# A change to a kernel

A Trainium2 kernel in raw Bass. Each change is traced through the code before it is run; then its result is given, and at the end why.

## The inputs

From the reference program:

~~~python
kernel_name = 'mk_lm_tower_d2_tok_ids4096_r4_f92cc0'
~~~

The reference program's inputs, by name, type and shape:

~~~text
x: int32 [8, 512]
L0_tok_embed_table: float32 [8000, 1024]
L0_tok_W1: float32 [4, 128, 256]
L0_tok_b1: float32 [4, 256]
L0_tok_W2: float32 [4, 256, 256]
L0_tok_b2: float32 [4, 256]
L0_tok_W3: float32 [4, 256, 1024]
L0_tok_b3: float32 [4, 1024]
L0_attn_bv_q: float32 [4, 256]
L0_attn_bv_k: float32 [4, 256]
L0_attn_bv_v: float32 [4, 256]
L0_ffn_base_W: float32 [1024, 1024]
L0_ffn_base_b: float32 [1024]
L0_ffn_router_W: float32 [15, 1024]
L0_ffn_router_b: float32 [15]
L0_ffn_A: float32 [8, 16, 1024]
L0_ffn_B: float32 [8, 1024, 16]
L0_ffn_expert_map: int32 [15]
L1_attn_w_down: float32 [128, 1024]
L1_attn_b_down: float32 [128]
L1_attn_w_up: float32 [1024, 128]
L1_attn_b_up: float32 [1024]
L1_attn_gate1: float32 []
L1_attn_hy_in_w: float32 [552, 128]
L1_attn_hy_conv_w: float32 [288, 1, 7]
L1_attn_hy_conv_b: float32 [288]
L1_attn_hy_dt_bias: float32 [4]
L1_attn_hy_A_log: float32 [4]
L1_attn_hy_D: float32 [4]
L1_attn_hy_fcD_w: float32 [4, 256]
L1_attn_hy_norm_w: float32 [256]
L1_attn_hy_out_w: float32 [128, 256]
L1_ffn_A: float32 [64, 16, 1024]
L1_ffn_B: float32 [64, 1024, 16]
L1_ffn_Wr: float32 [64, 1024]
~~~

## The kernel

This version passes the check below. Parts that the changes do not touch are left out, as marked.

~~~python
from contextlib import ExitStack
import numpy as np
import concourse.bass as bass
from concourse import mybir
F32 = mybir.dt.float32
F32R = mybir.dt.float32r
I32 = mybir.dt.int32
ACT = mybir.ActivationFunctionType
ALU = mybir.AluOpType
AX = mybir.AxisListType.X
ds = bass.ds
P = 128
B, T, D = 8, 512, 1024
TT = T // P
DC = D // P
N_TOK, CANVAS, E_POS, HID = 8000, 125, 4, 256
N_POS = CANVAS * E_POS
H, HD = 4, 256
HC = HD // P
NR, E0, R0 = 15, 8, 16
RA = NR + 1 + E0 * R0
DM, DIN, DST, NH, HDIM, DCONV = 128, 256, 16, 4, 64, 7
# ... lines 23 to 28 left out
NB = BF + NH
# ... lines 30 to 49 left out
        self.eng, self.sem, self.n = eng, sem, 0
# ... lines 51 to 57 left out
class Norm:
    def __init__(self, nc, ctx, name):
        sb = lambda n, s: ctx.enter_context(nc.sbuf_tensor(name + n, s, F32))
        self.stats, self.mean_var, self.var, self.rstd = sb("stats", [P, 2, 6]), sb("mv", [P, 2]), sb("var", [P, 1]), sb("rstd", [P, 1])
        self.scale, self.shift = sb("scale", [P, 1]), sb("shift", [P, 1])
        self.var_ready = ctx.enter_context(nc.semaphore(name + "var_ready"))
        self.rstd_ready = ctx.enter_context(nc.semaphore(name + "rstd_ready"))
    def rows(self, dve, chain, dst, src, n):
        dve.bn_stats(self.stats[:, 0, :], src[:, 0:D // 2])
        chain(dve.bn_stats(self.stats[:, 1, :], src[:, D // 2:D]))
        chain(dve.bn_aggr(self.mean_var[:], self.stats[:]))
        dve.tensor_scalar(self.var[:], self.mean_var[:, 1:2], EPS, None, ALU.add).then_inc(self.var_ready, 1)
        dve.wait_ge(self.rstd_ready, n + 1)
        return dve.tensor_scalar(dst, src, self.mean_var[:, 0:1], self.rstd[:, 0:1], ALU.subtract, ALU.mult)
    def with_residual(self, dve, chain, rows):
        dve.tensor_scalar(self.scale[:], self.rstd[:], 1.0, None, ALU.add)
        chain(dve.scalar_tensor_tensor(self.shift[:], self.mean_var[:, 0:1], -1.0, self.rstd[:], ALU.mult, ALU.mult))
        return dve.tensor_scalar(rows, rows, self.scale[:, 0:1], self.shift[:, 0:1], ALU.mult, ALU.add)
    def serve(self, pool, neg_half, n):
        pool.wait_ge(self.var_ready, n + 1)
        pool.tensor_tensor(self.rstd[:], self.var[:], neg_half[:], ALU.pow).then_inc(self.rstd_ready, 1)
def tables(nc, I, persist, W, scratch):
    ident, ids_emb, ids_pos = persist["ident"], persist["ids_emb"], persist["ids_pos"]
    baseH, baseL, qk, vb = W["baseH"], W["baseL"], W["qk"], W["vb"]
# ... lines 82 to 130 stand in the diff
            act.dma_start(W["lora_b"][:], I["lora_b"]).then_inc(const_ld, 16)
            act.dma_start(W["down"][:], I["w_down"].rearrange("(c p) n -> p c n", p=P)).then_inc(const_ld, 16)
            act.dma_start(W["b_down"][:], I["b_down"]).then_inc(const_ld, 16)
            act.dma_start(W["base_b"][:], I["base_b"].to_broadcast([P, D])).then_inc(const_ld, 16)
            act.dma_start(W["router_b"][:], I["router_b"].to_broadcast([P, NR])).then_inc(const_ld, 16)
            act.dma_start(W["emap_i"][:], I["expert_map"].to_broadcast([P, NR])).then_inc(const_ld, 16)
            for c in range(2):
# ... lines 138 to 155 stand in the diff
            pool.affine_select(out=ident[:], in_=ident[:], compare_op=ALU.not_equal, fill=1.0, base=0,
# ... lines 157 to 166 stand in the diff
            chain(dve.tensor_scalar(turns[:], turns[:], pos_in[:, 1:2], ROUND, ALU.add, ALU.add))
            chain(dve.tensor_scalar(turns[:], turns[:], -ROUND, None, ALU.add))
            chain(dve.scalar_tensor_tensor(ang[:], turns[:], -PI_A, ang[:], ALU.mult, ALU.add))
            chain(dve.scalar_tensor_tensor(ang[:], turns[:], -PI_B, ang[:], ALU.mult, ALU.add))
# ... lines 171 to 176 stand in the diff
            chain(dve.tensor_scalar(t2[:], idf[:], float(N_TOK + N_POS), None, ALU.is_ge))
            chain(dve.tensor_tensor(idf[:], idf[:], t0[:], ALU.add))
            chain(dve.tensor_scalar(t0[:], t1[:], -1.0, 1.0, ALU.mult, ALU.add))
            chain(dve.tensor_tensor(t0[:], t0[:], idf[:], ALU.mult))
# ... lines 181 to 205 stand in the diff
                dve.tensor_tensor(baseL[:, c, :], stage[:, c % 2, :], baseH[:, c, :].bitcast(F32),
# ... lines 207 to 229 stand in the diff
            for e in range(E0):
                last = dve.tensor_scalar(W["onehot"][:, e, :], W["emap"][:], float(e), None, ALU.is_equal)
            chain(last)
# ... lines 233 to 268 stand in the diff
        sb = lambda n, s, d=F32: ctx.enter_context(nc.sbuf_tensor(n, s, d))
# ... lines 270 to 276 stand in the diff
        room = nc.lookup_mloc(kT).addr
        x2HL = [nc.alloc_sbuf_tensor_at(f"x2_{k}", [P, DC, P], F32R, offset=room + k * D * 4) for k in range(4)]
        att = sb("att", [P, 2, TT, T])
        att_flat = att[:].rearrange("p a s t -> p (a s t)")
        x3 = [att_flat[:, k * D:(k + 1) * D] for k in range(2)]
        x3T = [att_flat[:, (2 + k) * D:(3 + k) * D].rearrange("p (c t) -> p c t", c=DC) for k in range(2)]
        xT_flat = xT[:].rearrange("p c t -> p (c t)")
        x2 = [xT_flat[:, k * D:(k + 1) * D] for k in range(2)]
        x2F = [xT_flat[:, (2 + k) * D:(3 + k) * D].rearrange("p (c t) -> p c t", c=DC) for k in range(2)]
        x2H, x2L = [x2HL[0][:], x2HL[2][:]], [x2HL[1][:], x2HL[3][:]]
        hres = sb("hres", [P, TT, D])
        hw, hwT = sb("hw", [P, E0 * R0]), sb("hwT", [P, P])
        lg, rep, ex, top = sb("lg", [P, NR]), sb("rep", [P, NR]), sb("ex", [P, NR]), sb("top", [P, 8])
        pr, w8 = sb("pr", [P, E0, NR]), sb("w8", [P, E0])
        nmax, esum, rinv = sb("nmax", [P, 1]), sb("esum", [P, 1]), sb("rinv", [P, 1])
        cur_emb, cur_pos = sb("cur_emb", [P, TT], I32), sb("cur_pos", [P, TT], I32)
        ps = lambda n, s: ctx.enter_context(nc.psum_tensor(n, s, F32))
        ptr = ps("ptr", [P, 2, 512])
# ... lines 295 to 301 stand in the diff
        ra_full, ra_free, nmax_ready, ex_ready = sem("ra_full"), sem("ra_free"), sem("nmax_ready"), sem("ex_ready")
        hw_ready, x3_ready, down_full, down_out = sem("hw_ready"), sem("x3_ready"), sem("down_full"), sem("down_out")
        res_ready, res_stored, vchain, h2_done = sem("res_ready"), sem("res_stored"), sem("vchain2"), sem("h2_done")
        out_half, x2F_ready = sem("out_half"), sem("x2F_ready")
        TRN = DC + 5 * TT
        block = ctx.enter_context(nc.Block())
        raw_ra, baseH, baseL, lora_b, down = W["raw_ra"], W["baseH"], W["baseL"], W["lora_b"], W["down"]
        @block.gpsimd
        def _(pool):
            neg_half = persist["neg_half"]
            def gather_tokens():
                for t in range(TT):
                    pool.indirect_dma_start(emb[:, t, :], None, I["embed"],
                                            bass.IndirectOffsetOnAxis(ap=cur_emb[:, t:t + 1], axis=0),
                                            bounds_check=N_TOK - 1, oob_is_err=False).then_inc(emb_part, 16)
            def gather_positions(i):
                pool.wait_ge(emb_part, i * 64 + 64)
                pool.sem_inc(gather_go, 1)
                for t in range(TT):
                    pool.indirect_dma_start(emb[:, t, :], None, scratch["pos"],
# ... lines 322 to 328 stand in the diff
            with pool.Fori(0, B) as b:
                norm.serve(pool, neg_half, b * NORMS + TT)
                pool.wait_ge(emb_used, b + 1)
                pool.sem_inc(gather_go, 1)
                pool.wait_ge(idx_ready, b + 2)
                pool.sem_inc(gather_go, 1)
                gather_tokens()
                norm.serve(pool, neg_half, b * NORMS + TT + 1)
                gather_positions(b + 1)
                for n in range(TT + 2, NORMS + TT):
                    norm.serve(pool, neg_half, b * NORMS + n)
        @block.sync
        def _(sp):
            with sp.Fori(0, B) as b:
                for t in range(TT):
                    sp.wait_ge(res_ready, b * TT + t + 1)
                    sp.dma_start(scratch["res"][ds(b, 1), t, :, :].rearrange("a p d -> (a p) d"),
# ... lines 346 to 348 left out
        def _(dve):
            chain = Chain(dve, vchain)
            def next_lists(i):
                dve.tensor_copy(cur_emb[:], persist["ids_emb"][:, ds(i * TT, TT)])
                dve.tensor_copy(cur_pos[:], persist["ids_pos"][:, ds(i * TT, TT)]).then_inc(idx_ready, 1)
            def norm1(i, t):
                if t == 0:
                    dve.wait_ge(emb_ready, i * 64 + 64)
                norm.rows(dve, chain, x1[:, t, :], emb[:, t, :], count()).then_inc(x1_ready, 1)
# ... lines 358 to 361 left out
            def scale_k(n0):
                for c in range(DC):
                    dve.wait_ge(tr_out, n0 + c + 3)
                    dve.tensor_scalar(kT[:, c, :], xT[:, c, :], W["qk"][:, c:c + 1], None, ALU.mult).then_inc(k_ready, 1)
# ... lines 366 to 370 left out
            with dve.Fori(0, B) as b:
                done[:] = [b * NORMS + TT, 0]
                next_lists(b + 1)
                def mask(h):
                    for s in range(TT):
                        dve.wait_ge(sc_sig, b * H * TT + h * TT + s + 3)
                        diag = att[:, h % 2, s, s * P:(s + 1) * P]
                        dve.tensor_tensor(diag, diag, causal[:], ALU.mult).then_inc(att_ready, 1)
                def add_head(h):
                    cols = slice(h * HD, (h + 1) * HD)
                    dve.wait_ge(out_full, b * (H + TT) + h + 1)
# ... lines 382 to 387 left out
                    dve.wait_ge(out_free, b * (H + TT) + h + 3)
                    chain(dve.tensor_tensor(acc, acc, emb[:, :, cols], ALU.add))
                def add_last_head(half):
# ... lines 391 to 393 left out
                    else:
                        dve.wait_ge(out_full, b * (H + TT) + h + 1)
                    ts, cols = slice(2 * half, 2 * half + 2), slice(h * HD, (h + 1) * HD)
# ... lines 397 to 399 left out
                    if half == 1:
                        dve.engine_nop().then_inc(out_free, 1)
                    chain(dve.tensor_tensor(acc, acc, emb[:, ts, cols], ALU.add))
                    if half == 1:
                        dve.engine_nop().then_inc(emb_used, 1)
# ... lines 405 to 412 left out
                def norm2(t):
                    norm.rows(dve, chain, x2[t % 2], hres[:, t, :], count()).then_inc(x2_ready, 1)
                    dve.tensor_tensor(hres[:, t, :], hres[:, t, :], W["base_b"][:], ALU.add).then_inc(h2_done, 1)
                def low_part(t):
                    dve.wait_ge(tr_out, b * TRN + DC + TR2[t] + 4)
                    dve.tensor_tensor(x2L[t % 2], x2F[t % 2], x2H[t % 2].bitcast(F32), ALU.subtract).then_inc(x2L_ready, 1)
                def route(t):
# ... lines 420 to 434 left out
                    dve.engine_nop().then_inc(hw_ready, 1)
                    dve.engine_nop().then_inc(ra_free, 1)
                def add_ffn(t):
                    dve.wait_ge(out_full, b * (H + TT) + H + t + 1)
                    dve.wait_ge(h2_done, b * TT + t + 1)
                    dve.tensor_tensor(hres[:, t, :], hres[:, t, :], pout[:, t % 2, :], ALU.add).then_inc(out_free, 1)
                    dve.wait_ge(out_free, b * (H + TT) + H + t + 3)
# ... lines 442 to 457 left out
        def _(act):
# ... lines 459 to 464 left out
            def take_x1(n0):
                for c in range(DC):
                    act.wait_ge(tr_full, n0 + c + 1)
                    act.activation(xT[:, c, :], ptr[:, (TR1 + c) % 2, :], ACT.Copy).then_inc(tr_out, 1)
            take_x1(0)
            with act.Fori(0, B) as b:
                for h in range(H):
                    if h >= 2:
                        act.wait_ge(out_full, b * (H + TT) + h - 1)
                    for s in range(TT):
                        k = h * TT + s
                        act.wait_ge(sc_full, b * H * TT + k + 1)
                        act.activation(att[:, h % 2, s, s * P:T], psc[:, k % 2, 0:T - s * P], ACT.Sigmoid,
                                       scale=4.0 * HD ** -0.5).then_inc(sc_sig, 1)
                def take2(t):
                    n0 = DC + TR2[t]
                    src = [ptr[:, (n0 + g) % 2, :].rearrange("p (c t) -> p c t", c=DC // 2) for g in range(2)]
                    half = [slice(g * DC // 2, (g + 1) * DC // 2) for g in range(2)]
                    for g in range(2):
                        act.wait_ge(tr_full, b * TRN + n0 + g + 1)
                        act.activation(x2F[t % 2][:, half[g], :], src[g], ACT.Copy).then_inc(x2F_ready, 1)
                    for g in range(2):
                        act.activation(x2H[t % 2][:, half[g], :], src[g], ACT.Copy).then_inc(tr_out, 1)
                def take3(t):
                    for g in range(2):
                        n = DC + TR3[t] + g
                        act.wait_ge(tr_full, b * TRN + n + 1)
                        src = ptr[:, n % 2, :].rearrange("p (c t) -> p c t", c=DC // 2)
                        act.activation(x3T[t % 2][:, g * DC // 2:(g + 1) * DC // 2, :], src, ACT.Copy).then_inc(tr_out, 1)
                take2(0)
                for t in range(TT):
                    act.wait_ge(nmax_ready, b * TT + t + 1)
                    act.activation(ex[:], lg[:], ACT.Exp, bias=nmax[:, 0:1], accum_out=esum[:, 0:1]).then_inc(ex_ready, 1)
# ... lines 498 to 501 left out
                    act.activation(hwT[:], ptr[:, n % 2, 0:P], ACT.Copy).then_inc(tr_out, 1)
# ... lines 503 to 507 left out
                act.activation(persist["xm"][:, ds(b, T, B)], psc[:, 1, :], ACT.Gelu,
                               bias=W["b_down"][:, 0:1]).then_inc(down_out, 1)
        @block.tensor
        def _(pe):
# ... lines 512 to 519 left out
            with pe.Fori(0, B) as b:
# ... lines 521 to 523 left out
                def scores(h):
                    pe.wait_ge(k_ready, b * DC + HC * (h + 1))
                    for s in range(TT):
                        k = h * TT + s
                        pe.wait_ge(sc_sig, b * H * TT + k + 1)
# ... lines 529 to 534 left out
                def attn_out(h):
                    pe.wait_ge(att_ready, b * H * TT + (h + 1) * TT)
                    pe.wait_ge(out_free, b * (H + TT) + h + 1)
# ... lines 538 to 552 left out
                def turn(src, n0):
                    for g in range(2):
                        dst = bank(n0 + g)
# ... lines 556 to 568 left out
                def base(t):
                    pe.wait_ge(out_free, b * (H + TT) + H + t + 1)
# ... lines 571 to 580 left out
                def turn_hw(t):
                    pe.wait_ge(hw_ready, b * TT + t + 1)
                    dst = bank(DC + TRW[t])
                    pe.transpose(dst[:, 0:P], hw[:], ident[:]).then_inc(tr_full, 1)
# ... lines 585 to 616 left out
def hydra(nc, I, persist, scratch):
    ident = persist["ident"]
    with ExitStack() as ctx:
        sb = lambda n, s, d=F32: ctx.enter_context(nc.sbuf_tensor(n, s, d))
        sem = lambda n: ctx.enter_context(nc.semaphore(n))
# ... lines 622 to 628 left out
        bias = sb("bias", [P, NB])
# ... lines 630 to 636 left out
        before = sb("before", [P, DCONV - 1 + B, BF])
# ... lines 638 to 650 left out
        py, po = ps("py", [P, 2, 512]), ps("po", [P, 2, 512])
        cur_ready = sem("cur_ready")
        w_ld, w_ready, w_half = sem("hw_ld"), sem("hw_ready2"), sem("w_half")
# ... lines 654 to 666 left out
        def spread_tiles(eng, k, tiles):
            mask = block_mask[:].rearrange("p (a n) -> p a n", a=1).broadcast_to([P, NH, P])
            for n in tiles:
                src = mixT[k][:, n, :].rearrange("p (a t h) -> p h a t", a=1, h=NH).broadcast_to([P, NH, 16, B])
# ... lines 671 to 682 left out
        def _(sp):
            for dst, name in ((in_w[:], "in_z"), (conv_in[:], "in_x"), (bcdt_w[:], "in_bcdt"), (conv_bx[:], "conv_bx"),
                              (conv_x[:], "conv_x"), (norm_w[:], "hy_norm")):
                sp.dma_start(dst, I[name]).then_inc(w_ld, 16)
            sp.dma_start(bias[:], I["hy_bias"].to_broadcast([P, NB])).then_inc(w_ld, 16)
            sp.dma_start(conv_bc[:].rearrange("p c k -> p (c k)"), I["conv_bc"].to_broadcast([P, DCONV * DTB])).then_inc(w_ld, 16)
            sp.dma_start(fcd[:], I["fcd"].rearrange("(c p) n -> p c n", p=P)).then_inc(w_ld, 16)
            sp.dma_start(out_w[:], I["hy_out"].rearrange("(c p) n -> p c n", p=P)).then_inc(w_ld, 16)
            sp.dma_start(a_half[:], I["a_log"].to_broadcast([P, 2 * NH])).then_inc(w_ld, 16)
            sp.dma_start(gate[:, 0:1], I["gate1"].to_broadcast([P, 1])).then_inc(w_ld, 16)
            def bounce(i, k):
                sp.wait_ge(mix_ready, i + 1)
                sp.dma_start(scratch["mix"][ds(i * P, P), :], mix[k][:].rearrange("p s c -> p (s c)")).then_inc(mix_st[k], 16)
# ... lines 696 to 742 left out
        def _(act):
            act.wait_ge(w_ld, 16 * NW)
            act.wait_ge(w_ready, 1)
            act.activation(a_half[:], a_half[:], ACT.Exp, scale=0.5).then_inc(w_ready, 1)
# ... lines 747 to 751 left out
            def take_x(i, k, blk):
                if blk == 0:
                    awaited(act, xc_ready, i)
                for c in range(2):
                    act.wait_ge(cv_full, i * 8 + 2 * blk + c + 1)
                    cols = slice(blk * 512, (blk + 1) * 512)
                    act.activation(xraw[:, c, cols], pcv[:, c, :], ACT.Copy)
                    act.activation(xs[k][:, c, cols], pcv[:, c, :], ACT.Copy, scale=conv_x[:, c, DCONV - 1:DCONV]).then_inc(cv_out, 1)
# ... lines 760 to 762 left out
            def silu_x(i, k):
                act.wait_ge(xc_ready, i + 1)
                for c in range(2):
                    act.activation(xs[k][:, c, :], xs[k][:, c, :], ACT.Silu, bias=conv_bx[:, c:c + 1]).then_inc(xs_ready, 1)
# ... lines 767 to 770 left out
            def take_rows(i):
                act.wait_ge(t_full, i + 1)
                act.activation(before[:, DCONV - 1:, :], pst[:, 0, 0:B * BF].rearrange("p (s n) -> p s n", s=B), ACT.Copy).then_inc(t_out, 1)
# ... lines 774 to 776 left out
            def take_gates(i, k):
                act.wait_ge(g_full, i + 1)
                act.activation(rows[k][:, :, BF:NB], pst[:, 1, 0:B * NH].rearrange("p (s n) -> p s n", s=B), ACT.Copy).then_inc(g_out, 1)
            def take_xrows(i, k, half):
                for n in (2 * half, 2 * half + 1):
                    act.wait_ge(xr_full, i * 4 + n + 1)
                    act.activation(xrow[k][:, 2 * n:2 * n + 2, :],
                                   pst[:, n % 2, :].rearrange("p (a c) -> p a c", a=2), ACT.Copy).then_inc(xr_out, 1)
# ... lines 785 to 787 left out
            def root(i, blk):
                act.wait_ge(o_full, i * 2 + blk + 1)
                act.activation(rs[:], po[:, 1, :], ACT.Ln, bias=eps_col[:, 0:1], scale=1.0 / DIN).then_inc(log_ready, 1)
                act.wait_ge(log_ready, i * 2 + blk + 1)
                act.activation(rs[:], rs[:], ACT.Exp, scale=-0.5).then_inc(rs_ready, 1)
            def soft(i):
                act.wait_ge(u_ready, i + 1)
                act.activation(u[:], u[:], ACT.Exp).then_inc(ln_ready, 1)
                act.wait_ge(ln_ready, i * 2 + 1)
                act.activation(ln1[:], u[:], ACT.Ln, bias=1.0).then_inc(ln_ready, 1)
            def decays(i):
                act.wait_ge(dec_in, i + 1)
                act.activation(dec[:], dec[:], ACT.Exp, scale=-1.0).then_inc(dec_ready, 1)
# ... lines 801 to 840 left out
        def _(dve):
            chain = Chain(dve, vchain)
            dve.wait_ge(w_ld, 16 * NW)
# ... lines 844 to 875 left out
            def softplus(i, k):
                raw = raw_dt(k)
                dve.wait_ge(ln_ready, i * 2 + 2)
                chain(dve.tensor_scalar(pol[:], u[:], -1.0 / 6, None, ALU.mult))
                for coef in (1.0 / 5, -1.0 / 4, 1.0 / 3, -1.0 / 2, 1.0):
                    chain(dve.scalar_tensor_tensor(pol[:], pol[:], coef, u[:], ALU.add, ALU.mult))
                chain(dve.tensor_tensor(pol[:], pol[:], ln1[:], ALU.subtract))
                chain(dve.scalar_tensor_tensor(pol[:], u[:], 0.0625, pol[:], ALU.is_lt, ALU.mult))
                chain(dve.tensor_tensor(pol[:], pol[:], ln1[:], ALU.add))
                chain(dve.scalar_tensor_tensor(dt[:], raw, 0.0, pol[:], ALU.max, ALU.add))
                ah = a_half[:].rearrange("p (a h) -> p a h", a=1).broadcast_to([P, B, 2 * NH])
                chain(dve.tensor_tensor(dec[:], dt[:], ah, ALU.mult))
                chain(dve.scalar_tensor_tensor(dec[:], dec[:], 1e18, ah, ALU.min, ALU.mult))
                dve.tensor_scalar(dec[:], dec[:], 200.0, None, ALU.min).then_inc(dec_in, 1)
# ... lines 890 to 897 left out
            def mixing(i, k):
# ... lines 899 to 913 left out
                dve.tensor_tensor(flat[:, 0:B * B:B + 1, :], r[:, :, BF:NB], bias[:, BF:NB].rearrange("p (a h) -> p a h", a=1)
                                  .broadcast_to([P, B, NH]), ALU.add).then_inc(mix_ready, 1)
# ... lines 916 to 918 left out
            def convolve(i, k):
                dve.wait_ge(xraw_ready, i + 1)
                for d in range(1, DCONV):
                    for c in range(2):
                        acc = xs[k][:, c, :].rearrange("p (q s) -> p q s", s=B)[:, :, d:B]
                        src = xraw[:, c, :].rearrange("p (q s) -> p q s", s=B)[:, :, 0:B - d]
# ... lines 925 to 927 left out
                dve.engine_nop().then_inc(xc_ready, 1)
            def gated(i, k, blk):
                dve.wait_ge(y_full, i * 2 + blk + 1)
                cols = slice(blk * 512, (blk + 1) * 512)
                dve.tensor_tensor(yz[:], py[:], zs[k][:, :, cols], ALU.mult).then_inc(yz_ready, 1)
# ... lines 933 to 971 left out
        def _(pe):
            pe.wait_ge(w_ld, 16 * NW)
# ... lines 974 to 992 left out
            def project_gates(i, k):
                pe.wait_ge(xs_ready, i * 2 + 2)
                for s in range(B):
                    dst = pst[:, 1, s * NH:(s + 1) * NH]
# ... lines 997 to 1071 left out
def experts(nc, I, persist, scratch, out):
    ident, neg_half, xm = persist["ident"], persist["neg_half"], persist["xm"]
    KR = KE * RANK
    with ExitStack() as ctx:
        sb = lambda n, s, d=F32: ctx.enter_context(nc.sbuf_tensor(n, s, d))
        sem = lambda n: ctx.enter_context(nc.semaphore(n))
# ... lines 1078 to 1091 left out
        w_ld, stage_ld, stage_used, stage_high = sem("ew_ld"), [sem(f"estage{k}") for k in range(4)], sem("estage_used"), sem("estage_high")
# ... lines 1093 to 1116 left out
        def _(sp):
            for n, (src, _, _, c) in enumerate(chunks):
                if n >= TT:
                    sp.wait_ge(stage_used, n - TT + 1)
                sp.dma_start(h[:, n % TT, :], src[c * P:(c + 1) * P, :]).then_inc(stage_ld[n % TT], 16)
            def load(t):
                if t.exists:
                    awaited(sp, out_st[t.k], 16 * t.i)
                    sp.dma_start(h[:, t.k, :], scratch["res"][at(t.i), t.k, :, :].rearrange("a p d -> (a p) d")).then_inc(res_ld[t.k], 16)
# ... lines 1126 to 1140 left out
        def _(pool):
            def bias(t):
# ... lines 1143 to 1149 left out
            pool.wait_ge(w_ld, 48)
# ... lines 1151 to 1153 left out
        def _(act):
            act.dma_start(wr[:], I["wr"].rearrange("(c p) n -> p c n", p=P)).then_inc(w_ld, 16)
            act.dma_start(up[:], I["w_up"]).then_inc(w_ld, 16)
            act.dma_start(b_up[:], I["b_up"].to_broadcast([P, D])).then_inc(w_ld, 16)
            for n, (_, high, _, c) in enumerate(chunks):
                act.wait_ge(stage_ld[n % TT], 16 * (n // TT + 1))
                act.activation(high[:, c, :], h[:, n % TT, :], ACT.Copy).then_inc(stage_high, 1)
            def take_mid(t):
                if t.exists:
                    awaited(act, up_full, 2 * t.n - 2)
                    act.activation(mid[:, t.k % 2, :], xm[:, ds(t.i + t.k * P * B, P, B)], ACT.Copy).then_inc(mid_ready, 1)
            def step(t):
                if t.after(-1).exists:
                    last = t.after(-1)
                    for g in range(2):
                        act.wait_ge(t6_full, 2 * last.n + g + 1)
                        act.activation(gH[:, 4 * g:4 * g + 4, :], ptr[:, g, :].rearrange("p (c t) -> p c t", c=4), ACT.Copy).then_inc(t6_high, 1)
                if t.exists:
                    act.wait_ge(nmax_ready, t.n + 1)
                    act.activation(ex[:], sc[:], ACT.Exp, bias=nmax[:, 0:1]).then_inc(ex_ready, 1)
                take_mid(t.after(2))
                if t.after(1).exists:
                    nxt = t.after(1)
                    src = [ptr[:, g, :].rearrange("p (c t) -> p c t", c=4) for g in range(2)]
                    for g in range(2):
                        act.wait_ge(t5_full, 2 * nxt.n + g + 1)
                        act.activation(xF[:, 4 * g:4 * g + 4, :], src[g], ACT.Copy).then_inc(xF_ready, 1)
                    for g in range(2):
                        act.activation(xH[:, 4 * g:4 * g + 4, :], src[g], ACT.Copy).then_inc(t5_out, 1)
# ... lines 1183 to 1185 left out
        def _(dve):
            chain = Chain(dve, vchain)
            for n, (_, high, low, c) in enumerate(chunks):
                dve.wait_ge(stage_high, n + 1)
                dve.tensor_tensor(low[:, c, :], h[:, n % TT, :], high[:, c, :].bitcast(F32), ALU.subtract).then_inc(stage_used, 1)
# ... lines 1191 to 1197 left out
            def gates(t):
                dve.wait_ge(sc_full, t.n + 1)
                chain(dve.tensor_copy(sc[:], psc[:, 0:KE]))
                dve.engine_nop().then_inc(sc_used, 1)
# ... lines 1202 to 1219 left out
            def step(t):
# ... lines 1221 to 1225 left out
                if last.exists:
                    for g in range(2):
                        dve.wait_ge(t6_high, 2 * last.n + g + 1)
                        dve.tensor_tensor(gL[:, 4 * g:4 * g + 4, :], ptr[:, g, :].rearrange("p (c t) -> p c t", c=4),
                                          gH[:, 4 * g:4 * g + 4, :].bitcast(F32), ALU.subtract).then_inc(t6_low, 1)
# ... lines 1231 to 1234 left out
                if nxt.exists:
                    dve.wait_ge(t5_out, 2 * nxt.n + 2)
                    dve.tensor_tensor(xL[:], xF[:], xH[:].bitcast(F32), ALU.subtract).then_inc(xL_ready, 1)
# ... lines 1238 to 1245 left out
        def _(pe):
            pe.wait_ge(w_ld, 48)
# ... lines 1248 to 1298 left out
def at(i):
    return slice(i, i + 1) if isinstance(i, int) else ds(i, 1)
def program(nc, I, out, stages=4, dbg=None):
    with ExitStack() as ctx:
        sb = lambda n, s, d=F32: ctx.enter_context(nc.sbuf_tensor(n, s, d))
        persist = {"ident": sb("ident", [P, P]), "causal": sb("causal", [P, P]), "xm": sb("xm", [P, T * B]), "neg_half": sb("neg_half", [P, 1]),
                   "ids_emb": sb("ids_emb", [P, (B + 1) * TT], I32), "ids_pos": sb("ids_pos", [P, (B + 1) * TT], I32)}
        scratch = {"pos": nc.dram_tensor("pos_rows", [N_POS, D], F32).ap(),
                   "res": nc.dram_tensor("residual", [B, TT, P, D], F32).ap(),
                   "mix": nc.dram_tensor("mixing", [2 * T, B * B * NH], F32).ap()}
        with ExitStack() as wctx:
            wb = lambda n, s, d=F32: wctx.enter_context(nc.sbuf_tensor(n, s, d))
            W = {"baseH": wb("baseH", [P, DC, D], F32R), "baseL": wb("baseL", [P, DC, D], F32R),
# ... lines 1312 to 1318 stand in the diff
            hydra(nc, I, persist, scratch)
        if dbg:
            dbg(nc, persist, scratch)
        if stages >= 4:
            experts(nc, I, persist, scratch, out)
def layout(inputs):
    a = {k: np.asarray(v) for k, v in inputs.items()}
    f = np.float32
    half = P // 2
    freq = np.exp(np.arange(half, dtype=f) * f(-np.log(100.0) / (half - 1))).astype(f)
    pos_const = np.zeros((P, 2 + N_POS), f)
    pos_const[:, 0] = np.concatenate([freq, freq])
    pos_const[half:, 1] = 0.25
    pos_const[:, 2:] = np.arange(N_POS, dtype=f)
    ids = np.zeros((P, (B + 1) * TT), np.int32)
    ids[:, :B * TT] = a["x"].reshape(B * TT, P).T
    row = lambda v: np.ascontiguousarray(v.reshape(1, -1))
    con = np.ascontiguousarray
    ra_w = np.zeros((D, RA), f)
    ra_w[:, :NR] = a["L0_ffn_router_W"].T
    ra_w[:, NR + 1:] = a["L0_ffn_A"].reshape(E0 * R0, D).T
    b12 = np.stack([a["L0_tok_b1"], a["L0_tok_b2"]], 1).reshape(E_POS * 2, 2, P)
    return {
# ... lines 1342 to 1348 stand in the diff
        "in_z": con(a["L1_attn_hy_in_w"][:DIN].T), "in_x": con(a["L1_attn_hy_in_w"][DIN:2 * DIN].T),
        "in_bcdt": con(a["L1_attn_hy_in_w"][2 * DIN:].T),
        "conv_bx": con(a["L1_attn_hy_conv_b"][:DIN].reshape(2, P).T),
        "hy_bias": con(np.concatenate([a["L1_attn_hy_conv_b"][DIN:]] + [a["L1_attn_hy_dt_bias"]] * 2 + [a["L1_attn_hy_D"]]).reshape(1, NB)),
        "hy_norm": con(a["L1_attn_hy_norm_w"].reshape(2, P).T),
        "conv_x": con(a["L1_attn_hy_conv_w"][:DIN, 0, :].reshape(2, P, DCONV).transpose(1, 0, 2)),
        "conv_bc": con(a["L1_attn_hy_conv_w"][DIN:, 0, :].reshape(1, -1)), "fcd": con(a["L1_attn_hy_fcD_w"].T),
        "hy_out": con(a["L1_attn_hy_out_w"].T), "a_log": con(np.concatenate([a["L1_attn_hy_A_log"]] * 2).reshape(1, -1)),
        "gate1": con(a["L1_attn_gate1"].reshape(1, 1)),
        "ea_w": con(a["L1_ffn_A"].transpose(2, 1, 0).reshape(D, RANK * KE)),
        "eb_w": con(a["L1_ffn_B"].transpose(2, 0, 1).reshape(RANK * KE, D)),
        "wr": con(a["L1_ffn_Wr"].T), "w_up": con(a["L1_attn_w_up"].T), "b_up": row(a["L1_attn_b_up"]),
        "w_down": con(a["L1_attn_w_down"].T), "b_down": a["L1_attn_b_down"].reshape(P, 1),
    }
def kernel(**inputs):
# ... lines 1364 to 1367 left out
    I = {k[3:]: nc.dram_tensor(k, v.shape, mybir.dt.from_np(v.dtype), kind="ExternalInput").ap() for k, v in arrays.items()}
# ... lines 1369 to 1371 left out
~~~

## The check

Each version is built for the chip and then run in the instruction-level simulator with its race detector on. The run must end, and the outputs must be finite and agree with the reference within bounds. A version can fail by a data race, a semaphore race, a deadlock, NaN or inf, wrong values, a read of memory that it has not written, or a refusal by the build. The simulator fills memory that was never written with NaN and refuses most reads of bytes that still belong to an earlier tile.

## Change 1, to the kernel above

~~~diff
--- before.py
+++ after.py
@@ -82,49 +82,52 @@
     with ExitStack() as ctx:
         sb = lambda n, s, d=F32: ctx.enter_context(nc.sbuf_tensor(n, s, d))
         sem = lambda n: ctx.enter_context(nc.semaphore(n))
+        NE = E_POS
         pos_in = sb("pos_in", [P, 2 + N_POS])
         ang = sb("ang", [P, N_POS])
         turns = sb("turns", [P, N_POS])
-        w1, w2, w3 = sb("w1", [P, HID]), sb("w2", [P, 2, HID]), sb("w3", [P, 2, D])
-        b12, b3 = sb("b12", [P, 2 * E_POS, 2]), sb("b3", [CANVAS, D])
-        h1, h2 = sb("h1", [P, 2, CANVAS]), sb("h2", [P, 2, CANVAS])
-        absx, lnx = sb("absx", [P, 2, CANVAS]), sb("lnx", [P, 2, CANVAS])
-        posrow = sb("posrow", [CANVAS, D])
+        w1, w2, w3 = sb("w1", [P, NE, HID]), sb("w2", [P, NE, 2, HID]), sb("w3", [P, NE, 2, D])
+        b12, b3, pick = sb("b12", [P, 2 * NE, 2]), sb("b3", [NE, D]), sb("pick", [NE, N_POS])
+        h1, h2 = sb("h1", [P, 2, N_POS]), sb("h2", [P, 2, N_POS])
+        room = [sb(f"room{k}", [P, D]) for k in range(2)]
+        absx, lnx = (room[k][:, 0:2 * N_POS].rearrange("p (c n) -> p c n", c=2) for k in range(2))
+        posrow = [room[k][0:CANVAS, :] for k in range(2)]
         stage = sb("stage", [P, 2, D])
-        bq, bk, bv = sb("bq", [P, H, HD]), sb("bk", [P, H, HD]), sb("bv", [P, H, HD])
-        sgn, alpha = sb("sgn", [P, H, HD]), sb("alpha", [P, H])
+        bv, sgn, alpha = sb("bv", [P, H, HD]), sb("sgn", [P, H, HD]), sb("alpha", [P, H])
+        bqk, sqk = sb("bqk", [P, 2 * DC]), sb("sqk", [P, 2 * DC])
+        aqk, mean_w = sb("aqk", [P, 2 * H]), sb("mean_w", [P, P])
         idf, t0, t1, t2 = (sb(n, [P, (B + 1) * TT]) for n in ("idf", "t0", "t1", "t2"))
         ids = sb("ids", [P, (B + 1) * TT], I32)
         ph = ctx.enter_context(nc.psum_tensor("ph", [P, 2, 512], F32))
-        pp = ctx.enter_context(nc.psum_tensor("pp", [P, 2, 512], F32))
-        pq = ctx.enter_context(nc.psum_tensor("pq", [P, 2, 512], F32))
-        in_ld, const_ld, stage_ld = sem("in_ld"), sem("const_ld"), [sem("stage_ld0"), sem("stage_ld1")]
-        w_ld, pos_st = sem("w_ld"), sem("pos_st")
+        pp = [ctx.enter_context(nc.psum_tensor(f"pp{k}", [P, 2, 512], F32)) for k in range(2)]
+        pq = ctx.enter_context(nc.psum_tensor("pq", [P, 512], F32))
+        pos_ld, in_ld, const_ld, stage_ld = sem("pos_ld"), sem("in_ld"), sem("const_ld"), [sem("stage_ld0"), sem("stage_ld1")]
+        w_ld, w3_ld, pos_st = [sem("w1_ld"), sem("w2_ld")], [sem(f"w3_ld{e}") for e in range(NE)], [sem("pos_st0"), sem("pos_st1")]
         stage_used, ident_done = sem("stage_used"), sem("ident_done")
-        ang_ready, sin_ready = sem("ang_ready"), sem("sin_ready")
+        ang_ready, sin_ready, ids_ready = sem("ang_ready"), sem("sin_ready"), sem("ids_ready")
         h_full, h_pre, h_exp, h_ready = sem("h_full"), sem("h_pre"), sem("h_exp"), sem("h_ready")
-        pos_full, pos_ready = sem("pos_full"), sem("pos_ready")
-        qk_row, qk_full = sem("qk_row"), sem("qk_full")
+        pos_full, pos_ready = sem("pos_full"), [sem("pos_ready0"), sem("pos_ready1")]
+        abs_ready, mean_full = sem("abs_ready"), sem("mean_full")
         vchain = sem("vchain")
         block = ctx.enter_context(nc.Block())
         @block.sync
         def _(sp):
-            sp.dma_start(pos_in[:], I["pos_const"]).then_inc(in_ld, 16)
+            sp.dma_start(pos_in[:], I["pos_const"]).then_inc(pos_ld, 16)
+            sp.dma_start(w1[:], I["W1"].rearrange("e p n -> p e n")).then_inc(w_ld[0], 16)
+            sp.dma_start(b12[:], I["b12"]).then_inc(in_ld, 16)
             sp.dma_start(ids[:], I["ids"]).then_inc(in_ld, 16)
-            sp.dma_start(b12[:], I["b12"]).then_inc(in_ld, 16)
-            for t, name in ((bq, "bv_q"), (bk, "bv_k"), (bv, "bv_v")):
-                sp.dma_start(t[:].rearrange("p h d -> p (h d)"), I[name].to_broadcast([P, D])).then_inc(in_ld, 16)
-            for e in range(E_POS):
-                if e:
-                    sp.wait_ge(pos_full, 2 * e)
-                    sp.wait_ge(pos_ready, e)
-                sp.dma_start(w1[:], I["W1"][e]).then_inc(w_ld, 16)
-                sp.dma_start(w2[:], I["W2"][e].rearrange("(c p) n -> p c n", p=P)).then_inc(w_ld, 16)
-                sp.dma_start(w3[:], I["W3"][e].rearrange("(c p) n -> p c n", p=P)).then_inc(w_ld, 16)
-                sp.dma_start(b3[:], I["b3"][e:e + 1, :].to_broadcast([CANVAS, D])).then_inc(w_ld, 16)
-                sp.wait_ge(pos_ready, e + 1)
-                sp.dma_start(scratch["pos"][e * CANVAS:(e + 1) * CANVAS, :], posrow[:]).then_inc(pos_st, 16)
-            sp.wait_ge(pos_st, 16 * E_POS)
+            sp.dma_start(bqk[:], I["bind_qk"]).then_inc(in_ld, 16)
+            sp.dma_start(b3[:], I["b3"]).then_inc(in_ld, 16)
+            sp.dma_start(pick[:], I["pick"]).then_inc(in_ld, 16)
+            sp.dma_start(w2[:].rearrange("p e c n -> p (e c) n"), I["W2"].rearrange("e (c p) n -> p (e c) n", p=P)).then_inc(w_ld[1], 16)
+            sp.dma_start(bv[:].rearrange("p h d -> p (h d)"), I["bv_v"].to_broadcast([P, D])).then_inc(in_ld, 16)
+            for e in range(NE):
+                sp.dma_start(w3[:, e], I["W3"][e].rearrange("(c p) n -> p c n", p=P)).then_inc(w3_ld[e], 16)
+            for e in range(NE):
+                sp.wait_ge(pos_ready[e % 2], 2 * (e // 2) + 2)
+                sp.dma_start(scratch["pos"][e * CANVAS:(e + 1) * CANVAS, :], posrow[e % 2]).then_inc(pos_st[e % 2], 16)
+            for k in range(2):
+                sp.wait_ge(pos_st[k], 16 * NE // 2)
         @block.scalar
         def _(act):
             act.dma_start(W["raw_ra"][:], I["ra_w"].rearrange("(c p) n -> p c n", p=P)).then_inc(const_ld, 16)
@@ -138,18 +141,29 @@
                 act.dma_start(stage[:, c, :], I["base_w"][c * P:(c + 1) * P, :]).then_inc(stage_ld[c % 2], 16)
             act.wait_ge(ang_ready, 1)
             act.activation(ang[:], ang[:], ACT.Sin).then_inc(sin_ready, 1)
-            for s in range(2 * E_POS):
-                act.wait_ge(h_pre, s + 1)
-                act.activation(lnx[:], absx[:], ACT.Exp).then_inc(h_exp, 1)
-                act.wait_ge(h_exp, 2 * s + 1)
-                act.activation(lnx[:], lnx[:], ACT.Ln, bias=1.0).then_inc(h_exp, 1)
-            for c in range(2, DC):
+            def fetch_base(c):
                 act.wait_ge(stage_used, c - 1)
                 act.dma_start(stage[:, c % 2, :], I["base_w"][c * P:(c + 1) * P, :]).then_inc(stage_ld[c % 2], 16)
+            for s in range(2):
+                act.wait_ge(h_pre, s + 1)
+                act.activation(lnx, absx, ACT.Exp).then_inc(h_exp, 1)
+                act.wait_ge(h_exp, 2 * s + 1)
+                act.activation(lnx, lnx, ACT.Ln, bias=1.0).then_inc(h_exp, 1)
+            for e in range(NE):
+                fetch_base(2 + e)
+                act.wait_ge(pos_full, 2 * e + 1)
+                if e >= 2:
+                    act.wait_ge(pos_st[e % 2], 16 * (e // 2))
+                elif e == 0:
+                    act.wait_ge(h_ready, 2)
+                act.activation(posrow[e % 2][:, 0:512], pp[e % 2][0:CANVAS, 0, :], ACT.Copy).then_inc(pos_ready[e % 2], 1)
+            for c in range(2 + NE, DC):
+                fetch_base(c)
             act.wait_ge(const_ld, 16 * 7)
         @block.gpsimd
         def _(pool):
             pool.memset(persist["neg_half"][:], -0.5)
+            pool.memset(mean_w[:], 1.0 / HD)
             pool.memset(ident[:], 0.0).then_inc(ident_done, 1)
             pool.memset(persist["causal"][:], 1.0).then_inc(ident_done, 1)
             pool.wait_ge(ident_done, 2)
@@ -157,10 +171,15 @@
                                pattern=[[-1, P]], channel_multiplier=1).then_inc(ident_done, 1)
             pool.affine_select(out=persist["causal"][:], in_=persist["causal"][:], compare_op=ALU.is_ge, fill=0.0,
                                base=0, pattern=[[1, P]], channel_multiplier=-1).then_inc(ident_done, 1)
+            pool.wait_ge(ids_ready, 1)
+            for t in range(TT):
+                pool.indirect_dma_start(W["emb"][:, t, :], None, I["embed"],
+                                        bass.IndirectOffsetOnAxis(ap=ids_emb[:, t:t + 1], axis=0),
+                                        bounds_check=N_TOK - 1, oob_is_err=False).then_inc(W["emb_part"], 16)
         @block.vector
         def _(dve):
             chain = Chain(dve, vchain)
-            dve.wait_ge(in_ld, 16 * 6)
+            dve.wait_ge(pos_ld, 16)
             chain(dve.tensor_scalar(turns[:], pos_in[:, 2:], 1.0 / CANVAS, float(CANVAS), ALU.mult, ALU.mult))
             chain(dve.tensor_scalar(ang[:], turns[:], pos_in[:, 0:1], None, ALU.mult))
             chain(dve.tensor_scalar(turns[:], ang[:], INV2PI, None, ALU.mult))
@@ -171,6 +190,7 @@
             chain(dve.tensor_scalar(turns[:, 0:1], pos_in[:, 1:2], float(2 * np.pi), None, ALU.mult))
             chain(dve.tensor_scalar(ang[:], ang[:], turns[:, 0:1], None, ALU.add))
             dve.tensor_scalar(ang[:], ang[:], 3.1415925, -3.1415925, ALU.min, ALU.max).then_inc(ang_ready, 1)
+            dve.wait_ge(in_ld, 16 * 6)
             chain(dve.tensor_copy(idf[:], ids[:]))
             chain(dve.tensor_scalar(t0[:], idf[:], 0.0, float(N_TOK), ALU.is_lt, ALU.mult))
             chain(dve.tensor_scalar(t1[:], idf[:], float(N_TOK), None, ALU.is_ge))
@@ -181,25 +201,44 @@
             chain(dve.tensor_tensor(t1[:], t1[:], t2[:], ALU.subtract))
             chain(dve.scalar_tensor_tensor(t0[:], t1[:], float(SKIP), t0[:], ALU.mult, ALU.add))
             chain(dve.tensor_copy(ids_emb[:], t0[:]))
+            dve.engine_nop().then_inc(ids_ready, 1)
             chain(dve.tensor_scalar(t0[:], idf[:], -float(N_TOK), None, ALU.add))
             chain(dve.tensor_tensor(t0[:], t0[:], t1[:], ALU.mult))
             chain(dve.tensor_scalar(t1[:], t1[:], -float(SKIP), float(SKIP), ALU.mult, ALU.add))
             chain(dve.tensor_tensor(t0[:], t0[:], t1[:], ALU.add))
             chain(dve.tensor_copy(ids_pos[:], t0[:]))
-            for src, dst in ((bq, bq), (bk, bk), (bv, vb)):
-                chain(dve.tensor_reduce(alpha[:], src[:], AX, ALU.add, apply_absolute_value=True))
-                chain(dve.tensor_scalar(alpha[:], alpha[:], 1.0 / HD, None, ALU.mult))
-                chain(dve.tensor_scalar(sgn[:], src[:], 0.0, 2.0, ALU.is_ge, ALU.mult))
-                for h in range(H):
-                    last = dve.tensor_scalar(sgn[:, h, :], sgn[:, h, :], -1.0, alpha[:, h:h + 1], ALU.add, ALU.mult)
-                    chain(last)
-                chain(dve.tensor_tensor(sgn[:], sgn[:], src[:], ALU.subtract))
-                chain(dve.tensor_tensor(dst[:], sgn[:], src[:], ALU.add))
-            dve.tensor_tensor(bq[:], bq[:], bk[:], ALU.mult).then_inc(qk_row, 1)
-            dve.wait_ge(ident_done, 4)
-            for n in range(2):
-                dve.wait_ge(qk_full, n + 1)
-                chain(dve.tensor_copy(qk[:, 4 * n:4 * n + 4], pq[:, n, 0:512:P]))
+            def softplus(s, h):
+                dve.wait_ge(h_full, s + 1)
+                for e in range(NE):
+                    own = slice(e * CANVAS, (e + 1) * CANVAS)
+                    for c in range(2):
+                        last = dve.tensor_scalar(h[:, c, own], ph[:, c, own], b12[:, 2 * e + s, c:c + 1], None, ALU.add)
+                chain(last)
+                dve.scalar_tensor_tensor(absx, h[:], -1.0, h[:], ALU.mult, ALU.min).then_inc(h_pre, 1)
+                chain(dve.tensor_scalar(h[:], h[:], 0.0, None, ALU.max))
+                dve.wait_ge(h_exp, 2 * s + 2)
+                dve.tensor_tensor(h[:], h[:], lnx, ALU.add).then_inc(h_ready, 1)
+            softplus(0, h1)
+            chain(dve.scalar_tensor_tensor(sqk[:], bqk[:], -1.0, bqk[:], ALU.mult, ALU.max))
+            dve.engine_nop().then_inc(abs_ready, 1)
+            chain(dve.tensor_reduce(alpha[:], bv[:], AX, ALU.add, apply_absolute_value=True))
+            chain(dve.tensor_scalar(alpha[:], alpha[:], 1.0 / HD, None, ALU.mult))
+            chain(dve.tensor_scalar(sgn[:], bv[:], 0.0, 2.0, ALU.is_ge, ALU.mult))
+            for h in range(H):
+                last = dve.tensor_scalar(sgn[:, h, :], sgn[:, h, :], -1.0, alpha[:, h:h + 1], ALU.add, ALU.mult)
+            chain(last)
+            chain(dve.tensor_tensor(sgn[:], sgn[:], bv[:], ALU.subtract))
+            chain(dve.tensor_tensor(vb[:], sgn[:], bv[:], ALU.add))
+            dve.wait_ge(mean_full, 1)
+            chain(dve.tensor_copy(aqk[:], pq[:, 0:2 * DC:HC]))
+            chain(dve.tensor_tensor(aqk[:], aqk[:], pq[:, 1:2 * DC:HC], ALU.add))
+            chain(dve.tensor_scalar(sqk[:], bqk[:], 0.0, 2.0, ALU.is_ge, ALU.mult))
+            by_head = lambda t: t[:].rearrange("p (h c) -> p h c", c=HC)
+            both = aqk[:].rearrange("p (h a) -> p h a", a=1).broadcast_to([P, 2 * H, HC])
+            chain(dve.scalar_tensor_tensor(by_head(sqk), by_head(sqk), -1.0, both, ALU.add, ALU.mult))
+            chain(dve.tensor_tensor(sqk[:], sqk[:], bqk[:], ALU.subtract))
+            chain(dve.tensor_tensor(sqk[:], sqk[:], bqk[:], ALU.add))
+            chain(dve.tensor_tensor(qk[:], sqk[:, 0:DC], sqk[:, DC:2 * DC], ALU.mult))
             def split_base(c):
                 dve.wait_ge(stage_ld[c % 2], 16 * (c // 2 + 1))
                 chain(dve.tensor_copy(baseH[:, c, :], stage[:, c % 2, :]))
@@ -207,23 +246,14 @@
                                   ALU.subtract).then_inc(stage_used, 1)
             split_base(0)
             split_base(1)
-            for e in range(E_POS):
-                for layer, h in ((0, h1), (1, h2)):
-                    s = 2 * e + layer
-                    dve.wait_ge(h_full, s + 1)
-                    for c in range(2):
-                        chain(dve.tensor_scalar(h[:, c, :], ph[:, c, 0:CANVAS], b12[:, 2 * e + layer, c:c + 1], None, ALU.add))
-                    dve.scalar_tensor_tensor(absx[:], h[:], -1.0, h[:], ALU.mult, ALU.min).then_inc(h_pre, 1)
-                    chain(dve.tensor_scalar(h[:], h[:], 0.0, None, ALU.max))
-                    dve.wait_ge(h_exp, 2 * s + 2)
-                    dve.tensor_tensor(h[:], h[:], lnx[:], ALU.add).then_inc(h_ready, 1)
-                dve.wait_ge(w_ld, 64 * (e + 1))
+            softplus(1, h2)
+            for e in range(NE):
+                split_base(2 + e)
                 dve.wait_ge(pos_full, 2 * e + 2)
-                if e:
-                    dve.wait_ge(pos_st, 16 * e)
-                chain(dve.tensor_tensor(posrow[:, 0:512], pp[0:CANVAS, 0, :], b3[:, 0:512], ALU.add))
-                dve.tensor_tensor(posrow[:, 512:D], pp[0:CANVAS, 1, :], b3[:, 512:D], ALU.add).then_inc(pos_ready, 1)
-            for c in range(2, DC):
+                if e >= 2:
+                    dve.wait_ge(pos_st[e % 2], 16 * (e // 2))
+                dve.tensor_copy(posrow[e % 2][:, 512:D], pp[e % 2][0:CANVAS, 1, :]).then_inc(pos_ready[e % 2], 1)
+            for c in range(2 + NE, DC):
                 split_base(c)
             dve.wait_ge(const_ld, 16 * 7)
             chain(dve.tensor_copy(W["emap"][:], W["emap_i"][:]))
@@ -233,36 +263,35 @@
             dve.wait_ge(stage_used, DC)
         @block.tensor
         def _(pe):
+            own = lambda e: slice(e * CANVAS, (e + 1) * CANVAS)
+            pe.wait_ge(sin_ready, 1)
+            pe.wait_ge(w_ld[0], 16)
+            for e in range(NE):
+                for c in range(2):
+                    last = pe.matmul(ph[:, c, own(e)], w1[:, e, c * P:(c + 1) * P], ang[:, own(e)], start=True, stop=True)
+            last.then_inc(h_full, 1)
+            pe.wait_ge(abs_ready, 1)
             pe.wait_ge(ident_done, 4)
-            pe.wait_ge(qk_row, 1)
-            row = bq[:].rearrange("p h d -> p (h d)")
-            for c in range(DC):
-                last = pe.transpose(pq[:, c // 4, (c % 4) * P:(c % 4 + 1) * P], row[:, c * P:(c + 1) * P], ident[:])
-                if c % 4 == 3:
-                    last.then_inc(qk_full, 1)
-            pe.wait_ge(sin_ready, 1)
-            for e in range(E_POS):
-                pe.wait_ge(w_ld, 64 * (e + 1))
-                if e:
-                    pe.wait_ge(h_ready, 2 * e)
-                for c in range(2):
-                    last = pe.matmul(ph[:, c, 0:CANVAS], w1[:, c * P:(c + 1) * P], ang[:, e * CANVAS:(e + 1) * CANVAS],
-                                     start=True, stop=True)
-                last.then_inc(h_full, 1)
-                pe.wait_ge(h_ready, 2 * e + 1)
+            pe.matmul(pq[:, 0:2 * DC], mean_w[:], sqk[:], start=True, stop=True).then_inc(mean_full, 1)
+            pe.wait_ge(h_ready, 1)
+            pe.wait_ge(w_ld[1], 16)
+            for e in range(NE):
                 for c in range(2):
                     for k in range(2):
-                        last = pe.matmul(ph[:, c, 0:CANVAS], w2[:, k, c * P:(c + 1) * P], h1[:, k, :],
+                        last = pe.matmul(ph[:, c, own(e)], w2[:, e, k, c * P:(c + 1) * P], h1[:, k, own(e)],
                                          start=k == 0, stop=k == 1)
-                last.then_inc(h_full, 1)
-                pe.wait_ge(h_ready, 2 * e + 2)
-                if e:
-                    pe.wait_ge(pos_ready, e)
+            last.then_inc(h_full, 1)
+            pe.wait_ge(h_ready, 2)
+            pe.wait_ge(in_ld, 16 * 6)
+            for e in range(NE):
+                pe.wait_ge(w3_ld[e], 16)
+                if e >= 2:
+                    pe.wait_ge(pos_ready[e % 2], 2 * (e // 2))
                 for n in range(2):
+                    cols = slice(n * 512, (n + 1) * 512)
                     for k in range(2):
-                        last = pe.matmul(pp[0:CANVAS, n, :], h2[:, k, :], w3[:, k, n * 512:(n + 1) * 512],
-                                         start=k == 0, stop=k == 1)
-                    last.then_inc(pos_full, 1)
+                        pe.matmul(pp[e % 2][0:CANVAS, n, :], h2[:, k, own(e)], w3[:, e, k, cols], start=k == 0, stop=False)
+                    pe.matmul(pp[e % 2][0:CANVAS, n, :], pick[:, own(e)], b3[:, cols], start=False, stop=True).then_inc(pos_full, 1)
 def attend(nc, I, persist, W, scratch):
     ident, causal = persist["ident"], persist["causal"]
     with ExitStack() as ctx:
@@ -270,7 +299,7 @@
         sem = lambda n: ctx.enter_context(nc.semaphore(n))
         norm = Norm(nc, ctx, "a_")
         NORMS = 3 * TT
-        emb = sb("emb", [P, TT, D])
+        emb, emb_part = W["emb"], W["emb_part"]
         x1 = sb("x1", [P, TT, D])
         xT = sb("xT", [P, DC, T])
         kT = sb("kT", [P, DC, T])
@@ -295,7 +324,7 @@
         psc = ps("psc", [P, 2, 512])
         pout = ps("pout", [P, 2, D])
         gather_go = sem("gather_go")
-        idx_ready, emb_part, emb_ready, emb_used = sem("idx_ready"), sem("emb_part"), sem("emb_ready"), sem("emb_used")
+        idx_ready, emb_ready, emb_used = sem("idx_ready"), sem("emb_ready"), sem("emb_used")
         x1_ready, tr_full, tr_out = sem("x1_ready"), sem("tr_full"), sem("tr_out")
         k_ready, sc_full, sc_sig, att_ready = sem("k_ready"), sem("sc_full"), sem("sc_sig"), sem("att_ready")
         out_full, out_free, x2_ready, x2L_ready = sem("out_full"), sem("out_free"), sem("x2_ready"), sem("x2L_ready")
@@ -322,7 +351,6 @@
                                             bass.IndirectOffsetOnAxis(ap=cur_pos[:, t:t + 1], axis=0),
                                             bounds_check=N_POS - 1, oob_is_err=False).then_inc(emb_ready, 16)
             pool.wait_ge(idx_ready, 1)
-            gather_tokens()
             gather_positions(0)
             for t in range(TT):
                 norm.serve(pool, neg_half, t)
@@ -1312,7 +1340,8 @@
                  "raw_ra": wb("raw_ra", [P, DC, RA]), "lora_b": wb("lora_b", [P, D]), "down": wb("down", [P, DC, DM]),
                  "b_down": wb("b_down", [P, 1]), "base_b": wb("base_b", [P, D]), "router_b": wb("router_b", [P, NR]),
                  "emap_i": wb("emap_i", [P, NR], I32), "emap": wb("emap", [P, NR]), "onehot": wb("onehot", [P, E0, NR]),
-                 "qk": wb("qk", [P, DC]), "vb": wb("vb", [P, H, HD])}
+                 "qk": wb("qk", [P, DC]), "vb": wb("vb", [P, H, HD]),
+                 "emb": wb("emb", [P, TT, D]), "emb_part": wctx.enter_context(nc.semaphore("emb_part"))}
             tables(nc, I, persist, W, scratch)
             attend(nc, I, persist, W, scratch)
         if stages >= 3:
@@ -1342,7 +1371,8 @@
         "pos_const": pos_const, "ids": ids, "embed": a["L0_tok_embed_table"],
         "W1": a["L0_tok_W1"], "W2": a["L0_tok_W2"], "W3": a["L0_tok_W3"], "b3": a["L0_tok_b3"],
         "b12": con(b12.transpose(2, 0, 1)),
-        "bv_q": row(a["L0_attn_bv_q"]), "bv_k": row(a["L0_attn_bv_k"]), "bv_v": row(a["L0_attn_bv_v"]),
+        "bind_qk": con(np.concatenate([a["L0_attn_bv_q"].reshape(DC, P).T, a["L0_attn_bv_k"].reshape(DC, P).T], 1)),
+        "bv_v": row(a["L0_attn_bv_v"]), "pick": np.repeat(np.eye(E_POS, dtype=f), CANVAS, 1),
         "base_w": con(a["L0_ffn_base_W"].T), "base_b": row(a["L0_ffn_base_b"]), "ra_w": ra_w,
         "router_b": row(a["L0_ffn_router_b"]), "expert_map": row(a["L0_ffn_expert_map"]),
         "lora_b": con(a["L0_ffn_B"].transpose(0, 2, 1).reshape(E0 * R0, D)),
~~~

### Trace

1. Hunks in order.
 - `tables` storage: all-expert `w1`, `w2`, `w3`, `h1`, `h2`; `room0/1` shared by `absx`/`lnx` and `posrow`; `b3` is now [NE, D]; new `pick`, `bqk`, `sqk`, `aqk`, `mean_w`. PSUM becomes `ph` 2 banks, `pp0`, `pp1` 2 each, `pq` 1. New semaphores `pos_ld`, `w_ld[2]`, `w3_ld[4]`, `pos_st[2]`, `pos_ready[2]`, `ids_ready`, `abs_ready`, `mean_full`.
 - sync: loads regrouped, stores alternate.
 - scalar: two softplus passes, then `fetch_base` interleaved with half of each position row.
 - gpsimd: `mean_w` memset, first token gather into `W["emb"]`.
 - vector: batched softplus, column-form q/k binarisation, interleaved `split_base`.
 - tensor: batched layers, mean matmul, bias by `pick`.
 - `attend`: `emb` and `emb_part` come from `W`, first `gather_tokens()` removed.
 - `layout`: `bind_qk`, `pick`.

2. Does SBUF still fit? The sum is close, so in bytes per partition. persist: 512+512+16384+4+144+144 = 17700. W: 32768·2+4608+4096+4096+4+4096+60+60+60+480+32+4096+16384 = 103608. tables: `pos_in` 2008, `ang` 2000, `turns` 2000, `w1` 4096, `w2` 8192, `w3` 32768, `b12` 64, `b3` 4096, `pick` 2000, `h1`+`h2` 8000, rooms 8192, `stage` 8192, `bv`+`sgn` 8192, `alpha` 16, `bqk`+`sqk` 128, `aqk` 32, `mean_w` 512, four id tiles 576, `ids` 144: 91208. Total 212516 against about 208 KiB (about 212,800), the usable size the Trainium skill's page "SBUF — State Buffer" gives. Slack is about 300. Rounding each tensor to 32 bytes adds 60+40+152 = 252, giving 212768, still just under. A coarser rounding or constants the builder reserves could break it; no printed line shows either. This remains a live risk.

3. PSUM: 2+4+1 = 7 banks of 8. `ph[:, c, own(e)]` reaches column 500, or 2000 bytes, inside one bank.

4. Do batched groups in one `ph` bank damage each other? Layer 1 issues e=0..3 with `start=True` into disjoint columns. The "PSUM — Partial Sum Buffer" page says a starting matmul clears bits, not data. Layer 2 finishes k=0, k=1 for a column range before the next starts, so no open group is cleared. Layer 2 overwrites `ph` after `pe.wait_ge(h_ready, 1)`, and that increment comes after the eight DVE reads, closed by `chain(last)`.

5. Load counts. `in_ld`: b12, ids, bqk, b3, pick, bv = 6, and both waits ask 96, the full total. `pos_ld`, each `w_ld` and each `w3_ld` have one DMA. `w1` is covered by `w_ld[0]`, `w2` by `w_ld[1]`, `w3[:, e]` by `w3_ld[e]`, `b3`/`pick` by PE's `in_ld` wait. `b12` is read by DVE after its own `in_ld` wait. Every new operand has a writer ahead of its reader.

6. Softplus handshake. s=0: DVE writes `absx`, `h_pre`=1; ACT Exp gives `h_exp`=1, Ln gives 2; DVE waits 2 and adds, `h_ready`=1. s=1: DVE rewrites `absx` after having seen `h_exp` 2, so ACT's read is over; ACT rewrites `lnx` after `h_pre` 2, which follows DVE's first add. Then `h_exp` 4, `h_ready` 2. In between, the max rewrites `h` in place behind the instruction reading it, with no wait between. Values: min(-h,h) = -|h|, then max(h,0)+ln(1+exp(-|h|)): right.

7. Can position rows overwrite `absx`/`lnx`? `room0` is written by ACT for e=0 after `act.wait_ge(h_ready, 2)`; `room1` for e=1 comes later in ACT's order. DVE's halves follow its own add and `h_exp` 4. No overlap survives.

8. Row pipeline. e=0: ACT waits `pos_full` 1, reads `pp0` bank 0; DVE waits 2, reads bank 1; `pos_ready[0]`=2. SP waits 2·0+2=2 and stores, `pos_st[0]`=16. e=1 is the same on index 1. e=2: PE waits `pos_ready[0]` ≥ 2, so both readers are done with `pp0`; ACT and DVE wait `pos_st[0]` ≥ 16; SP waits 4. Could ACT's e=2 increment stand in for DVE's e=0? It cannot, because ACT's e=2 copy needs the store, which needs both e=0 increments. e=3 mirrors this with index 1. Final waits are 32 on each. One store per semaphore is in flight at a time.
 ACT reads bank 0 while PE fills bank 1 of the same `pp`: separate banks, no collision.

9. Interleave with the base weights. ACT e=0 fetches c=2 after `stage_used` ≥ 1; DVE did splits 0 and 1 before softplus(1). e=1: c=3 after 2. e=2: c=4 after 3, which DVE's split 2 at its e=0 supplies. e=3: c=5 after 4, then c=6,7. DVE split 4 needs ACT's fetch 4, and ACT reaches it after its e=1 half, which needs only `pos_full` 3. PE's e=1 has no `pos_ready` wait. No cycle forms. `stage_ld[k]` has a single load outstanding since the next fetch follows the split.

10. PE order with the mean: layer 1, then `abs_ready`, raised by DVE after softplus(0), whose `h_exp` 2 depends on ACT alone. DVE waits `mean_full` after the v work; PE raises it before waiting `h_ready`. `ident_done` 4 comes from gpsimd before `ids_ready` matters. `mean_w` is set without its own increment, but each Q7 core runs its share before the ident memset's share, and `ident_done` counts that later instruction on all cores; PE's wait of 4 therefore covers `mean_w`.

11. Mean arithmetic: `mean_w`=1/256, so column j of `pq` is the sum over 128 partitions of |b|/256, on every partition. Slices 0:16:2 and 1:16:2 give 8 each, matching `aqk` [P,8]; q heads 0..3, k heads 4..7. `both` broadcasts [P,8,2] over the same (h c) layout. `bind_qk` column c holds element c·128+p, the old transpose's layout. `sqk` is overwritten only after `mean_full`. One PSUM input per DVE instruction: legal.

12. Bias matmul: lhsT `pick[:, own(e)]` is [4,125], rhs `b3[:, cols]` [4,512], output 125×512. `np.repeat(np.eye, 125, 1)` has ones in row e over columns e·125..e·125+124, selecting `b3[e]`. It has `start=False` after k=0 started the group, with the same output bytes. All matmuls start at row 0. The sum is complete before `pos_full` rises.

13. Early gather. `ids_ready` follows the chained write of `ids_emb`; columns 0..3 equal what `next_lists(0)` copies into `cur_emb`. Four DMAs raise `emb_part` to 64. In `attend`, `gather_positions(0)` waits 0·64+64 = 64 and then overwrites the rows skipped. Loop trip b=0 adds 64 and `gather_positions(1)` waits 128; b=7 waits 576 = 9·64. `W` outlives `tables`, and `ids_emb` is in `persist`, so a gather crossing the block boundary touches no freed bytes. The increments of `gather_go` are unchanged.

14. Leftover DMAs into freed `tables` memory: `in_ld`, `w_ld`, `w3_ld`, `const_ld`, `stage_ld`, `pos_st` are all waited in full. `attend` drops its own `emb`, so its total is the same as before.

15. Weighing: no ordering or value fault appears. The riskiest new access is the reuse of `room0/1` by the position rows, closed by `act.wait_ge(h_ready, 2)` and the `pos_st` waits. The remaining danger is the space sum, within a few hundred bytes of the limit. The forecast is a pass, with a build refusal as the chief alternative.

Verdict before the run: it passes the check (chance of passing: 80 in 100).

### Result

The version passed the check.

## Why change 1 passed

A near version failed with a semaphore race:

~~~text
SemaphoreRace: Activation (I-104) increments semaphore 124:pos_ready from 2 to 3 and is not ordered after SP (I-66)'s wait for it >= 2, which can be met by DVE (I-274) (incremented it to 2) and also by this update: on hardware the wait may pass after either.
~~~

From that version to this one:

~~~diff
--- before.py
+++ after.py
@@ -107,5 +107,5 @@
         ang_ready, sin_ready, ids_ready = sem("ang_ready"), sem("sin_ready"), sem("ids_ready")
         h_full, h_pre, h_exp, h_ready = sem("h_full"), sem("h_pre"), sem("h_exp"), sem("h_ready")
-        pos_full, pos_ready = sem("pos_full"), sem("pos_ready")
+        pos_full, pos_ready = sem("pos_full"), [sem("pos_ready0"), sem("pos_ready1")]
         abs_ready, mean_full = sem("abs_ready"), sem("mean_full")
         vchain = sem("vchain")
@@ -125,5 +125,5 @@
                 sp.dma_start(w3[:, e], I["W3"][e].rearrange("(c p) n -> p c n", p=P)).then_inc(w3_ld[e], 16)
             for e in range(NE):
-                sp.wait_ge(pos_ready, 2 * e + 2)
+                sp.wait_ge(pos_ready[e % 2], 2 * (e // 2) + 2)
                 sp.dma_start(scratch["pos"][e * CANVAS:(e + 1) * CANVAS, :], posrow[e % 2]).then_inc(pos_st[e % 2], 16)
             for k in range(2):
@@ -154,8 +154,8 @@
                 act.wait_ge(pos_full, 2 * e + 1)
                 if e >= 2:
-                    act.wait_ge(pos_st[e % 2], 16)
+                    act.wait_ge(pos_st[e % 2], 16 * (e // 2))
                 elif e == 0:
                     act.wait_ge(h_ready, 2)
-                act.activation(posrow[e % 2][:, 0:512], pp[e % 2][0:CANVAS, 0, :], ACT.Copy).then_inc(pos_ready, 1)
+                act.activation(posrow[e % 2][:, 0:512], pp[e % 2][0:CANVAS, 0, :], ACT.Copy).then_inc(pos_ready[e % 2], 1)
             for c in range(2 + NE, DC):
                 fetch_base(c)
@@ -252,6 +252,6 @@
                 dve.wait_ge(pos_full, 2 * e + 2)
                 if e >= 2:
-                    dve.wait_ge(pos_st[e % 2], 16)
-                dve.tensor_copy(posrow[e % 2][:, 512:D], pp[e % 2][0:CANVAS, 1, :]).then_inc(pos_ready, 1)
+                    dve.wait_ge(pos_st[e % 2], 16 * (e // 2))
+                dve.tensor_copy(posrow[e % 2][:, 512:D], pp[e % 2][0:CANVAS, 1, :]).then_inc(pos_ready[e % 2], 1)
             for c in range(2 + NE, DC):
                 split_base(c)
@@ -287,5 +287,5 @@
                 pe.wait_ge(w3_ld[e], 16)
                 if e >= 2:
-                    pe.wait_ge(pos_ready, 2 * e - 2)
+                    pe.wait_ge(pos_ready[e % 2], 2 * (e // 2))
                 for n in range(2):
                     cols = slice(n * 512, (n + 1) * 512)
~~~

The weakest place is the row hand-off: ACT copies columns 0:512, DVE copies 512:D, and SP must store only after both. The line that keeps it right is `sp.wait_ge(pos_ready[e % 2], 2 * (e // 2) + 2)`, on one semaphore per row buffer. For e=0 the wait is 2 on index 0, and only the two e=0 copies can supply it. ACT's e=2 increment comes after `act.wait_ge(pos_st[e % 2], 16 * (e // 2))`, which needs the e=0 store, hence SP's passed wait. PE's wait of 2 is safe too, since ACT's e=2 copy needs `pos_full` 5.

The near version used one `pos_ready`. ACT's e=1 copy has no `pos_st` wait, so ACT's e=0 and e=1 increments could make 2 before DVE's e=0 copy. The message says this of I-104, I-274 and SP's I-66; likely they are ACT e=1, DVE e=0 and the first store's wait. A store could then send a row whose second half is not written (not run on a chip).

The deciding rule lies behind the message: a wait must not be meetable by an increment that is ordered neither after it nor after the increments that it counts.

The trace in hindsight. The forecast was right. Step 8 decided it: it asked whether a later ACT increment could stand in for DVE's e=0, and closed this with the store wait; it looked at e=2, and the split semaphore already excludes e=1. The space sum recounts: 17700 + 103608 + 91208 = 212516, slack about 300, or under 100 after rounding to 32 bytes. Step 2's rounding was a guess; the result settles that the build accepts the layout. Step 13's `emb_part` counts hold (64, 128, 576). Step 4 leans on `Chain`, whose body is also left out. Step 10's order of `mean_w` before `ident_done` holds for the checker; the operands start on the same partition.

To carry over. When two engines each fill half of alternating buffers and count on a semaphore, check whether one engine's increment for the next buffer can replace the other's missing one; a semaphore per buffer, with reuse gated by the store, excludes it.
